# A change to a kernel

A Trainium2 kernel in raw Bass. Each change is traced through the code before it is run; then its result is given, and at the end why.

## The inputs

From the reference program:

~~~python
kernel_name = 'mk_adaln_ffn_d2_seqx_r8_5d3135'
~~~

The reference program's inputs, by name, type and shape:

~~~text
x: float32 [128, 32, 512]
cond_128: float32 [128, 128]
fside_S_0: float32 [32]
L0_cond_W0: float32 [128, 128]
L0_cond_b0: float32 [128]
L0_cond_W1: float32 [128, 128]
L0_cond_b1: float32 [128]
L0_cond_W2: float32 [128, 8]
L0_cond_b2: float32 [8]
L0_cond_weight: float32 [8, 32, 32, 1]
L0_cond_bias_k: float32 [8, 32]
L0_ffn_W_base: float32 [512, 512]
L0_ffn_b_base: float32 [512]
L0_ffn_enc0: float32 [32, 512]
L0_ffn_enc1: float32 [8, 512]
L0_ffn_coefs0: float32 [3, 512, 32]
L0_ffn_coefs1: float32 [3, 512, 8]
L0_ffn_mask0: bool [3, 512, 32]
L0_ffn_mask1: bool [3, 512, 8]
L1_cond_weight: float32 [32, 8, 9]
L1_cond_c_weight: float32 [32, 128]
L1_ffn_w1: float32 [1376, 512]
L1_ffn_w2: float32 [512, 1376]
L1_ffn_w3: float32 [1376, 512]
~~~

## The kernel

This version passes the check below. Parts that the changes do not touch are left out, as marked.

~~~python
import concourse.bass as bass
from concourse import mybir
from contextlib import ExitStack
FP32 = mybir.dt.float32
BF16 = mybir.dt.bfloat16
ALU = mybir.AluOpType
ACT = mybir.ActivationFunctionType
AX = mybir.AxisListType
P = 128
BATCH, CH, H = 128, 32, 512
PH = 4
Q = H // PH
TB = P // CH
TILES = BATCH // TB
KATT = 8
EXPERTS = 3
RANK = 40
GROUPS, TAPS = 4, 9
GC = CH // GROUPS
SLOTS = TAPS + 2 * (PH - 1)
HID = 1376
HK = (HID + P - 1) // P
HL = HID - (HK - 1) * P
CHUNKS = [(0, 464), (464, 464), (928, 448)]
NC = len(CHUNKS)
CW = 464
EGROUPS = [(0, 4), (4, 8), (8, HK)]
EPS = 1e-5
MAGIC = 12582912.0
U1, U2 = 4, 2
STAGE0 = 21
def build(nc, x, condT, w0, b0, w1c, b1, w2c, b2, kw, bias_k, wbT, b_base, enc, coefs, masks, fT,
          convw, cwT, fside, fw1, fw3, fw2, out):
    ctx = ExitStack()
    with ctx:
        def sb(name, shape, dt):
            return ctx.enter_context(nc.sbuf_tensor(name, shape, dt))
        def sem(name):
            return ctx.enter_context(nc.semaphore(name))
        x1_all = sb("x1_all", [P, TILES, H], FP32)
        zq_all = sb("zq_all", [P, TILES, PH, P], BF16)
        up_q = [sb(f"up_q{n}", [P, PH, HID], BF16) for n in range(2)]
        down_q = sb("down_q", [P, HK, H], BF16)
        step = sb("step", [P, TILES], FP32)
        ident = sb("ident", [P, P], FP32)
        wsum = sb("wsum", [P, 3, 2], FP32)
        wtot = sb("wtot", [P, 3, 2], FP32)
        wmean = sb("wmean", [P, 3], FP32)
        whalf = sb("whalf", [P, 2, 3], FP32)
        REGION = 10240
        region = sb("region", [P, REGION], FP32)
        used = [0]
        def cut(n):
            used[0] += n
            assert used[0] <= REGION, used[0]
            return region[:, used[0] - n:used[0]]
        mixw = cut(TILES * P).rearrange("p (t c) -> p t c", t=TILES)
# ... lines 58 to 61 left out
        used[0] = 0
        gate = cut(2 * HID).rearrange("p (s n) -> p s n", s=2)
        g = cut(2 * HID).rearrange("p (s n) -> p s n", s=2)
        gq = cut(2 * HID).rearrange("p (s n) -> p s n", s=2)
        hT = cut(HK * P).bitcast(BF16).rearrange("p (s k c) -> p s k c", s=2, k=HK)
        used[0] = used1
        yT = [sb(f"yT{s}", [P, PH, P], FP32) for s in range(2)]
# ... lines 69 to 76 left out
        neg = sb("neg", [P, HID], BF16)
        ft_sb = x1_all[:, 0:4, :]
        wb_sb = x1_all[:, 4:8, :]
        cf_sb = x1_all[:, 8, 0:EXPERTS * PH * RANK].rearrange("p (e n) -> p e n", e=EXPERTS)
        mcf = x1_all[:, 9, 0:EXPERTS * PH * RANK].rearrange("p (e n) -> p e n", e=EXPERTS)
        cfs = x1_all[:, 10, 0:2 * PH * RANK].rearrange("p (a n) -> p a n", a=2)
        mk_sb = x1_all[:, 11, 0:EXPERTS * PH * RANK // 4].bitcast(mybir.dt.uint8).rearrange("p (e n) -> p e n", e=EXPERTS)
        cond_sb = x1_all[:, 12, 0:BATCH]
        w0_sb = x1_all[:, 12, 128:256]
        w1c_sb = x1_all[:, 12, 256:384]
        h1_sb = x1_all[:, 13, 0:128]
        h2_sb = x1_all[:, 13, 128:256]
        w2c_sb = x1_all[:, 13, 256:264]
        cw_sb = x1_all[:, 13, 264:296]
        b0_sb = x1_all[:, 13, 296:297]
        b1_sb = x1_all[:, 13, 297:298]
        nmax = x1_all[:, 13, 298:299]
        esum = x1_all[:, 13, 299:300]
        einv = x1_all[:, 13, 300:301]
        e_sb = x1_all[:, 13, 304:312]
        att = x1_all[:, 13, 312:320]
        b2_sb = x1_all[0:1, 13, 320:328]
        fs_sb = x1_all[0:1, 13, 328:360]
        ones1 = x1_all[0:1, 13, 384:512]
        enc_sb = x1_all[0:RANK, 14, :]
        g_sb = x1_all[0:RANK, 15, :]
        attT = x1_all[0:KATT, 16, 0:BATCH]
        bk_sb = x1_all[0:KATT, 16, 128:160]
        cbv = x1_all[:, 16, 192:256]
        cbr = x1_all[:, 16, 256:384].rearrange("p (a n) -> p a n", a=2)
        cbs = x1_all[:, 16, 384:480].bitcast(BF16).rearrange("p (k a n) -> p k a n", k=3, a=2)
        kwr = zq_all[0:KATT, 8:24, :, :].rearrange("p t r c -> p (t r c)").bitcast(FP32).rearrange(
            "p (o j i) -> p o j i", o=CH, j=TB)
        bb_sb = x1_all[0:1, 17, :]
        bbr = x1_all[0:1, 18:20, :]
        bbs = x1_all[0:1, 20, :].bitcast(BF16)[:, 0:H]
        bbs2 = x1_all[0:1, 20, :].bitcast(BF16)[:, H:2 * H]
        bbs3 = x1_all[0:1, 19, :].bitcast(BF16)
        bb3 = sb("bb3", [P, H], BF16)
        sel = sb("sel", [P, 2, P], BF16)
        stage = x1_all[:, STAGE0:TILES, :].rearrange("p t n -> p (t n)")[:, 0:PH * HID]
        stage2 = x1_all[:, STAGE0:TILES, :].rearrange("p t n -> p (t n)")[:, 0:HK * H]
        ps = ctx.enter_context(nc.psum_tensor("ps", [P, 8, 512], FP32))
        ld_cond = sem("ld_cond")
        ld_fold = sem("ld_fold")
        ld_wb = sem("ld_wb")
        ld_bb = sem("ld_bb")
        ld_conv = sem("ld_conv")
        ld_rows = sem("ld_rows")
        zeroed = sem("zeroed")
# ... lines 127 to 129 left out
        attT_mm, aggb_mm, aggw_mm = sem("attT_mm"), sem("aggb_mm"), sem("aggw_mm")
        nmax_done, att_done, attT_done, cb_done = sem("nmax_done"), sem("att_done"), sem("attT_done"), sem("cb_done")
        bb_done, cfs_done, g_mm, g_ev = sem("bb_done"), sem("cfs_done"), sem("g_mm"), sem("g_ev")
        weff_mm, weff_ev, mix_ev, ctx_ev = sem("weff_mm"), sem("weff_ev"), sem("mix_ev"), sem("ctx_ev")
        ld_w = sem("ld_w")
        w_abs = sem("w_abs")
        pool0 = sem("pool0")
        w_free = sem("w_free")
        x_loaded = [sem(f"x_loaded{s}") for s in range(U1)]
        shuffled = [sem(f"shuffled{s}") for s in range(2)]
        yT_mm, yT_ev = sem("yT_mm"), sem("yT_ev")
        x1_mm, x1_done = sem("x1_mm"), sem("x1_done")
        z_mm, zmax_done, zmaxT_mm = sem("z_mm"), sem("zmax_done"), sem("zmaxT_mm")
        mraw_done, step_done, scale_done = sem("mraw_done"), sem("step_done"), sem("scale_done")
        srep_mm, srep_done, zs_done, zq_done = sem("srep_mm"), sem("srep_done"), sem("zs_done"), sem("zq_done")
        steps_kept = sem("steps_kept")
        deq_done, rowdeq_done = sem("deq_done"), sem("rowdeq_done")
        up_mm, gate_done, g_done = sem("up_mm"), sem("gate_done"), sem("g_done")
        gmax_done, gstep_done, gscale_done, gdeq_done = sem("gmax_done"), sem("gstep_done"), sem("gscale_done"), sem("gdeq_done")
        gq_done, hT_mm, hT_done = sem("gq_done"), sem("hT_mm"), sem("hT_done")
        down_mm, y_done, stored = sem("down_mm"), sem("y_done"), sem("stored")
        deq = sb("deq", [P, TILES, 2], FP32)
        rowdeq = sb("rowdeq", [P, 2, 2], FP32)
        gst = sb("gst", [P, 2, 4], FP32)
        def mix_copy(copy, half, j):
            src = ps[32 * j:32 * j + 32, 4 * half:4 * half + 4, :].rearrange(
                "p k (o t j) -> p (k o) t j", t=TILES, j=TB)[:, :, :, j]
            dst = mixw[32 * j:32 * j + 32, :, j * CH + 16 * half:j * CH + 16 * half + 16].rearrange("p t o -> p o t")
            return copy(dst, src)
        block = ctx.enter_context(nc.Block())
        @block.sync
        def _(sp):
            for dst, src in ((cond_sb, condT), (w0_sb, w0), (b0_sb, b0), (w1c_sb, w1c), (b1_sb, b1),
                             (w2c_sb, w2c), (b2_sb, b2), (cw_sb, cwT), (fs_sb, fside), (bk_sb, bias_k)):
                sp.dma_start(dst, src).then_inc(ld_cond, 16)
            for j in range(TB):
                sp.dma_start(kwr[:, :, j, :], kw).then_inc(ld_cond, 16)
            sp.dma_start(bb_sb, b_base).then_inc(ld_bb, 16)
            for t in range(U1):
                sp.dma_start(xs[:, t], x[t]).then_inc(x_loaded[t], 16)
            sp.wait_ge(zeroed, 1)
            sp.wait_ge(bb_done, 1)
            for k, part in enumerate((bbs, bbs2, bbs3[:, 0:H])):
                sp.dma_start(bb3[k:k + 1, :], part).then_inc(ld_rows, 16)
            sp.wait_ge(cb_done, 1)
            for a in range(2):
                for k in range(3):
                    sp.dma_start(rows6[3 * a + k:3 * a + k + 1, :].rearrange("p (b o) -> p b o", b=BATCH),
                                 cbs[:, k, a, :]).then_inc(ld_rows, 16)
            def shuffle(k, u):
                d = 2 + u
                s, tile = d % 2, 4 * k + d
                sp.wait_ge(x1_done, tile + 1)
                for b in range(TB):
                    sp.dma_start(x1p[s][:, b, 1:Q + 1],
                                 x1_all[b * CH:(b + 1) * CH, tile, :]).then_inc(shuffled[s], 16)
                if not (isinstance(k, int) and tile + U1 >= TILES):
                    sp.dma_start(xs[:, d % U1], x[tile + U1]).then_inc(x_loaded[d % U1], 16)
            shuffle(0, -2)
            shuffle(0, -1)
            with sp.Fori(0, 6) as k:
                for u in range(U1):
                    shuffle(k, u)
            for u in range(6):
                shuffle(6, u)
            with sp.Fori(0, TILES) as t:
                sp.wait_ge(y_done, t + 1)
                sp.dma_start(out[t], x1_all[:, t, :]).then_inc(stored, 16)
            sp.wait_ge(stored, 16 * TILES)
        @block.gpsimd
        def _(pool):
            n = [0]
            def link(ins):
                n[0] += 1
                ins.then_inc(pool0, 1)
                pool.wait_ge(pool0, n[0])
            nc.gpsimd.memset(bb3[:], 0.0)
            link(nc.gpsimd.memset(rows6, 0.0))
            nc.gpsimd.memset(ones1, 1.0)
            nc.gpsimd.memset(sel[:], 0.0).then_inc(pool0, 1)
            n[0] += 1
            nc.gpsimd.memset(ident[:], 0.0).then_inc(pool0, 1)
            n[0] += 1
            pool.wait_ge(pool0, n[0])
            nc.gpsimd.memset(sel[0:3, 0, :], 1.0)
            link(nc.gpsimd.memset(sel[0:6, 1, :], 1.0))
            nc.gpsimd.memset(sel[0:3, 1, :], 0.0)
            link(nc.gpsimd.affine_select(out=ident[:], in_=ident[:], compare_op=ALU.not_equal, fill=1.0,
                                         base=0, pattern=[[-1, P]], channel_multiplier=1))
            link(nc.gpsimd.memset(toep[:], 0.0))
            nc.gpsimd.memset(mixw, 0.0)
            nc.gpsimd.memset(x1p[0][:], 0.0)
            nc.gpsimd.memset(x1p[1][:], 0.0)
            link(nc.gpsimd.memset(wsum[:], 0.0))
            nc.gpsimd.nop().then_inc(zeroed, 1)
            for w in range(3):
                pool.wait_ge(w_abs, 2 * (w + 1))
                link(nc.gpsimd.partition_all_reduce(wtot[:, w, :], wsum[:, w, :], P, bass.bass_isa.ReduceOp.add))
                link(nc.gpsimd.tensor_tensor(wmean[:, w:w + 1], wtot[:, w, 0:1], wtot[:, w, 1:2], ALU.add))
                link(nc.gpsimd.tensor_scalar(wmean[:, w:w + 1], wmean[:, w:w + 1], 1.0 / (H * HID), EPS,
                                             ALU.mult, ALU.max))
                link(nc.gpsimd.tensor_scalar(whalf[:, 0, w:w + 1], wmean[:, w:w + 1], 0.5, None, ALU.mult))
                link(nc.gpsimd.tensor_scalar(whalf[:, 1, w:w + 1], wmean[:, w:w + 1], -0.5, None, ALU.mult))
                if w < 2:
                    parts = [(P, stage[:, r * HID:(r + 1) * HID], up_q[w][:, r, :], HID) for r in range(PH)]
                else:
                    parts = [(P, stage2[:, 2 * c * H:2 * (c + 1) * H],
                              down_q[:, 2 * c:2 * c + 2, :].rearrange("p k n -> p (k n)"), 2 * H)
                             for c in range((HK - 1) // 2)]
                    parts.append((HL, stage2[0:HL, (HK - 1) * H:HK * H], down_q[0:HL, HK - 1, :], H))
                for rows, src, dst, width in parts:
                    link(nc.gpsimd.tensor_scalar(neg[0:rows, 0:width], src, whalf[0:rows, 1, w:w + 1], None, ALU.is_lt))
                    link(nc.gpsimd.tensor_scalar(dst, src, whalf[0:rows, 0, w:w + 1], None, ALU.is_gt))
                    last = nc.gpsimd.tensor_tensor(dst, dst, neg[0:rows, 0:width], ALU.subtract)
                    link(last)
                nc.gpsimd.nop().then_inc(w_free, 1)
        @block.scalar
        def _(act):
            act.dma_start(cf_sb, coefs).then_inc(ld_fold, 16)
            act.dma_start(mk_sb, masks).then_inc(ld_fold, 16)
            act.dma_start(ft_sb, fT).then_inc(ld_fold, 16)
            act.dma_start(enc_sb, enc).then_inc(ld_fold, 16)
            act.dma_start(wb_sb, wbT).then_inc(ld_wb, 16)
            act.wait_ge(ld_cond, 16 * 14)
            act.wait_ge(h1_mm, 1)
            nc.scalar.activation(h1_sb, ps[:, 6, 0:BATCH], ACT.Gelu, bias=b0_sb).then_inc(h1_act, 1)
            act.wait_ge(h2_mm, 1)
            nc.scalar.activation(h2_sb, ps[:, 6, 128:256], ACT.Gelu, bias=b1_sb).then_inc(h2_act, 1)
            act.wait_ge(zeroed, 1)
            for r in range(PH):
                for gr in range(GROUPS):
                    p0 = gr * GC * PH + r
                    act.dma_start(toep[p0:p0 + (GC - 1) * PH + 1:PH, PH - 1 + r:PH - 1 + r + TAPS, gr * GC:(gr + 1) * GC],
                                  convw[gr]).then_inc(ld_conv, 16)
            act.wait_ge(nmax_done, 1)
            nc.scalar.activation(e_sb, ps[:, 7, 0:KATT], ACT.Exp, bias=nmax, accum_out=esum).then_inc(exp_act, 1)
            for half in range(2):
                act.wait_ge(aggw_mm, half + 1)
                for j in (2, 3):
                    mix_copy(nc.scalar.copy, half, j).then_inc(mix_ev, 1)
            for w, src in enumerate((fw1, fw3, fw2)):
                if w:
                    act.wait_ge(w_free, w)
                if w < 2:
                    for r in range(PH):
                        act.dma_start(stage[:, r * HID:(r + 1) * HID], src[:, r, :]).then_inc(ld_w, 16)
                    act.wait_ge(ld_w, 16 * PH * (w + 1))
                    nc.scalar.activation(up_q[w][:].rearrange("p r n -> p (r n)"), stage, ACT.Abs,
                                         accum_out=wsum[:, w, 0:1]).then_inc(w_abs, 2)
                else:
                    full = (HK - 1) * P
                    act.dma_start(stage2[:, 0:(HK - 1) * H].rearrange("p (k n) -> p k n", n=H),
                                  src[0:full, :].rearrange("(k p) n -> p k n", p=P)).then_inc(ld_w, 16)
                    act.dma_start(stage2[0:HL, (HK - 1) * H:HK * H], src[full:HID, :]).then_inc(ld_w, 16)
                    act.wait_ge(ld_w, 16 * (2 * PH + 2))
                    nc.scalar.activation(down_q[:, 0:HK - 1, :].rearrange("p k n -> p (k n)"),
                                         stage2[:, 0:(HK - 1) * H], ACT.Abs, accum_out=wsum[:, 2, 0:1]).then_inc(w_abs, 1)
                    nc.scalar.activation(down_q[0:HL, HK - 1, :], stage2[0:HL, (HK - 1) * H:HK * H], ACT.Abs,
                                         accum_out=wsum[0:HL, 2, 1:2]).then_inc(w_abs, 1)
            def silu(k, u, c):
                t = 2 * k + u
                c0, width = CHUNKS[c]
                bank = 2 * ((NC * u + c) % 2)
                act.wait_ge(up_mm, NC * t + c + 1)
                if c == 0:
                    act.wait_ge(rowdeq_done, t + 1)
                nc.scalar.activation(gate[:, u, c0:c0 + width], ps[:, bank, 0:width], ACT.Silu,
                                     scale=rowdeq[:, u, 0:1]).then_inc(gate_done, 1)
            def evacuate(k, u):
                t = 2 * k + u
                s = u % 2
                for e, (k0, k1) in enumerate(EGROUPS):
                    act.wait_ge(hT_mm, NC * t + e + 1)
                    if e == 0 and not (isinstance(k, int) and t < 2):
                        act.wait_ge(down_mm, t - 1)
                    rows = [(P, k0, k1)] if k1 < HK else [(P, k0, k1 - 1), (HL, k1 - 1, k1)]
                    for p, a, b in rows:
                        ins = nc.scalar.activation(
                            hT[0:p, s, a:b, :].rearrange("p k c -> p (k c)"),
                            ps[0:p, 4 + e, (a - k0) * P:(b - k0) * P], ACT.Copy, bias=-MAGIC)
                    ins.then_inc(hT_done, 1)
            def act_step(k, u, first=False):
                silu(k, u, 0)
                silu(k, u, 1)
                if not first:
                    evacuate(*((k, 0) if u else (k - 1, 1)))
                silu(k, u, 2)
# ... lines 317 to 323 left out
        def _(dve):
            n = [0]
            def link(ins):
                n[0] += 1
                ins.then_inc(dve0, 1)
                dve.wait_ge(dve0, n[0])
            V = nc.vector
            dve.wait_ge(ld_bb, 16)
            link(V.tensor_copy(bbs, bb_sb))
            link(V.tensor_tensor(bbr[:, 0, :], bb_sb, bbs, ALU.subtract))
            link(V.tensor_copy(bbs2, bbr[:, 0, :]))
            link(V.tensor_tensor(bbr[:, 0, :], bbr[:, 0, :], bbs2, ALU.subtract))
            V.tensor_copy(bbs3[:, 0:H], bbr[:, 0, :]).then_inc(bb_done, 1)
            dve.wait_ge(ld_fold, 64)
            link(V.tensor_tensor(mcf, cf_sb, mk_sb, ALU.mult))
# ... lines 339 to 359 left out
            link(V.tensor_tensor(cbr[:, :, CH:2 * CH], cbr[:, :, 0:CH], cbs[:, 1], ALU.subtract))
            V.tensor_copy(cbs[:, 2], cbr[:, :, CH:2 * CH]).then_inc(cb_done, 1)
            dve.wait_ge(zeroed, 1)
            for half in range(2):
                dve.wait_ge(aggw_mm, half + 1)
                for j in (0, 1):
                    mix_copy(V.tensor_copy, half, j).then_inc(mix_ev, 1)
            dve.wait_ge(ld_rows, 16 * 9)
            def absmax_z(k, d):
                t = 4 * k + d
                dve.wait_ge(z_mm, t + 1)
                V.tensor_reduce(zmax[:].rearrange("p (b c) -> p b c", b=TB),
                                ps[:, 4 + d % 2, :].rearrange("p (b r c) -> p b c r", b=TB, r=PH),
                                AX.X, ALU.max, apply_absolute_value=True).then_inc(zmax_done, 1)
# ... lines 374 to 382 left out
            def add_residual(k, d):
                t = 4 * k + d
                dve.wait_ge(x1_mm, t + 1)
                V.tensor_tensor(x1_all[:, t, :], ps[:, 2 + d % 2, :],
                                xs[:, d % U1].rearrange("p r q -> p (r q)"), ALU.add).then_inc(x1_done, 1)
            def evac_y(k, d):
                t = 4 * k + d
                dve.wait_ge(yT_mm, t + 1)
                V.tensor_copy(yT[d % 2][:].rearrange("p r c -> p (r c)"), ps[:, d % 2, :]).then_inc(yT_ev, 1)
# ... lines 392 to 431 left out
            def row_factors(k, u):
                t = 2 * k + u
                V.tensor_copy(rowdeq[:, u, :], deq[:, t, :]).then_inc(rowdeq_done, 1)
            def gated(k, u, c):
# ... lines 436 to 438 left out
                if c == 0:
                    dve.wait_ge(rowdeq_done, t + 1)
                dve.wait_ge(gate_done, NC * t + c + 1)
                if c == 0 and not (isinstance(k, int) and t < 2):
                    dve.wait_ge(gq_done, t - 1)
                V.scalar_tensor_tensor(g[:, u, c0:c0 + width], ps[:, bank, 0:width], rowdeq[:, u, 1:2],
                                       gate[:, u, c0:c0 + width], ALU.mult, ALU.mult).then_inc(g_done, 1)
            def quantise_g(k, u):
                t = 2 * k + u
                dve.wait_ge(g_done, NC * (t + 1))
                V.tensor_reduce(gst[:, u, 0:1], g[:, u, :], AX.X, ALU.max, apply_absolute_value=True).then_inc(gmax_done, 1)
                dve.wait_ge(gmax_done, t + 1)
                V.tensor_scalar(gst[:, u, 1:2], gst[:, u, 0:1], EPS, 1.0 / 127.0, ALU.max, ALU.mult).then_inc(gstep_done, 1)
                dve.wait_ge(gstep_done, t + 1)
                V.reciprocal(gst[:, u, 2:3], gst[:, u, 1:2]).then_inc(gscale_done, 1)
                dve.wait_ge(gscale_done, t + 1)
                if not (isinstance(k, int) and t < 2):
                    dve.wait_ge(hT_mm, NC * (t - 1))
                V.tensor_scalar(gq[:, u, :], g[:, u, :], gst[:, u, 2:3], MAGIC, ALU.mult, ALU.add).then_inc(gq_done, 1)
                V.tensor_scalar(gst[:, u, 3:4], gst[:, u, 1:2], wmean[:, 2:3], None, ALU.mult).then_inc(gdeq_done, 1)
            def finish(k, u):
                t = 2 * k + u
                dve.wait_ge(down_mm, t + 1)
                dve.wait_ge(gdeq_done, t + 1)
                V.scalar_tensor_tensor(x1_all[:, t, :], ps[:, 7, :], gst[:, u, 3:4], x1_all[:, t, :],
                                       ALU.mult, ALU.add).then_inc(y_done, 1)
            def dve_step2(k, u, first=False, last=False):
                for c in range(NC):
                    gated(k, u, c)
                if not last:
                    row_factors(*((k + 1, 0) if u else (k, 1)))
                quantise_g(k, u)
                if not first:
                    finish(*((k, 0) if u else (k - 1, 1)))
# ... lines 473 to 481 left out
        @block.tensor
        def _(pe):
            mm = nc.tensor.matmul
            pe.wait_ge(ld_cond, 16 * 14)
            mm(ps[:, 6, 0:BATCH], w0_sb, cond_sb, start=True, stop=True).then_inc(h1_mm, 1)
            pe.wait_ge(zeroed, 1)
            mm(ps[:, 5, CH:2 * CH], cond_sb, cw_sb, start=True, stop=False)
            mm(ps[:, 5, CH:2 * CH], ones1, fs_sb, start=False, stop=True).then_inc(ctx_mm, 1)
            pe.wait_ge(h1_act, 1)
            mm(ps[:, 6, 128:256], w1c_sb, h1_sb, start=True, stop=True).then_inc(h2_mm, 1)
            pe.wait_ge(cfs_done, 1)
            pe.wait_ge(ld_fold, 64)
# ... lines 494 to 501 left out
            for r in range(PH):
                mm(ps[:, r, :], enc_sb[:, r * Q:(r + 1) * Q], g_sb, start=True, stop=True).then_inc(weff_mm, 1)
            pe.wait_ge(att_done, 1)
            nc.tensor.transpose(ps[0:KATT, 7, 128:256], att, ident[:]).then_inc(attT_mm, 1)
            pe.wait_ge(attT_done, 1)
            mm(ps[:, 5, 0:CH], attT, bk_sb, start=True, stop=True).then_inc(aggb_mm, 1)
            pe.wait_ge(weff_ev, PH)
            pe.wait_ge(cb_done, 1)
            for o in range(CH):
                last = mm(ps[:, o // 4, (o % 4) * BATCH:(o % 4 + 1) * BATCH],
                          kwr[:, o].rearrange("p j i -> p (j i)"), attT, start=True, stop=True)
                if o % 16 == 15:
                    last.then_inc(aggw_mm, 1)
            pe.wait_ge(mix_ev, 8)
            pe.wait_ge(ld_rows, 16 * 9)
            pe.wait_ge(ld_conv, 16 * PH * GROUPS)
            def mix(k, d):
                t = 4 * k + d
                o = ps[:, d % 2, :]
                pe.wait_ge(x_loaded[d % U1], 16 * (k + d // U1 + 1))
                if not (isinstance(k, int) and t < 2):
                    pe.wait_ge(yT_ev, t - 1)
                rows = rows6[:, bass.ds(t * P, P)].rearrange("p (one c) -> p one c", one=1).to_broadcast([P, PH, P])
                mm(o, sel[:, 0, :], rows, start=True, stop=False)
                for r in range(PH):
                    last = mm(o[:, r * P:(r + 1) * P], xs[:, d % U1, r, :], mixw[:, t, :],
                              start=False, stop=(r == PH - 1))
                last.then_inc(yT_mm, 1)
# ... lines 530 to 553 left out
            def transpose_max(k, d):
                t = 4 * k + d
                pe.wait_ge(zmax_done, t + 1)
                nc.tensor.transpose(ps[:, 6 + d % 2, 0:P], zmax[:], ident[:]).then_inc(zmaxT_mm, 1)
# ... lines 558 to 596 left out
            def transpose_g(k, u):
                t = 2 * k + u
                pe.wait_ge(gq_done, t + 1)
                for e, (k0, k1) in enumerate(EGROUPS):
                    if not (isinstance(k, int) and t < 1):
                        pe.wait_ge(hT_done, NC * (t - 1) + e + 1)
                    for c in range(k0, k1):
                        w = P if c < HK - 1 else HL
                        last = nc.tensor.transpose(ps[0:w, 4 + e, (c - k0) * P:(c - k0 + 1) * P],
                                                   gq[:, u, c * P:c * P + w], ident[:])
                    last.then_inc(hT_mm, 1)
            def down(k, u):
                t = 2 * k + u
                if not (isinstance(k, int) and t < 1):
                    pe.wait_ge(y_done, t)
                for e, (k0, k1) in enumerate(EGROUPS):
                    pe.wait_ge(hT_done, NC * t + e + 1)
                    for c in range(k0, k1):
                        w = P if c < HK - 1 else HL
                        last = mm(ps[:, 7, :], hT[0:w, u, c, :], down_q[0:w, c, :],
                                  start=(c == 0), stop=(c == HK - 1))
                last.then_inc(down_mm, 1)
            def pe_step2(k, u, first=False):
                before = (k, 0) if u else (k - 1, 1)
                up(k, u, 0)
                up(k, u, 1)
                if not first:
                    transpose_g(*before)
                up(k, u, 2)
                if not first:
                    down(*before)
# ... lines 628 to 634 left out
def fourier():
    import numpy as np
    n = np.arange(H)
    f = np.zeros((H, H))
    f[0] = np.sqrt(H) / H
    for k in range(1, (H - 1) // 2 + 1):
        angle = 2 * np.pi * ((k * n) % H) / H
        f[2 * k - 1] = np.sqrt(H / 2.0) * 2 / H * np.cos(angle)
        f[2 * k] = np.sqrt(H / 2.0) * 2 / H * np.sin(angle)
    f[H - 1] = np.sqrt(H) / H * np.where(n % 2, -1.0, 1.0)
    return (f * 0.5).astype(np.float32)
def kernel(**inputs):
# ... lines 647 to 650 left out
    def phase(m):
        return m.reshape(m.shape[:-1] + (Q, PH)).swapaxes(-1, -2).reshape(m.shape)
    def chunked(m):
        return m.reshape(-1, P, m.shape[-1]).transpose(1, 0, 2)
    def per_expert(c0, c1):
        c = np.concatenate([c0, c1], axis=-1)
        return c.reshape(EXPERTS, PH, P, RANK).transpose(2, 0, 1, 3).reshape(P, EXPERTS, PH * RANK)
    arrays = {
        "x": phase(a["x"]).reshape(TILES, P, PH, Q),
        "condT": a["cond_128"].T,
        "w0": a["L0_cond_W0"], "b0": a["L0_cond_b0"].reshape(P, 1),
        "w1c": a["L0_cond_W1"], "b1": a["L0_cond_b1"].reshape(P, 1),
        "w2c": a["L0_cond_W2"], "b2": a["L0_cond_b2"].reshape(1, KATT),
        "kw": a["L0_cond_weight"].reshape(KATT, CH, CH), "bias_k": a["L0_cond_bias_k"],
        "wbT": chunked(phase(phase(a["L0_ffn_W_base"]).T)),
        "b_base": phase(a["L0_ffn_b_base"]).reshape(1, H),
        "enc": phase(np.concatenate([a["L0_ffn_enc0"], a["L0_ffn_enc1"]])),
        "coefs": per_expert(a["L0_ffn_coefs0"], a["L0_ffn_coefs1"]),
        "masks": per_expert(a["L0_ffn_mask0"], a["L0_ffn_mask1"]),
        "fT": chunked(phase(fourier())),
        "convw": a["L1_cond_weight"].reshape(GROUPS, GC, GC, TAPS)[..., ::-1].transpose(0, 2, 3, 1),
        "cwT": a["L1_cond_c_weight"].T, "fside": a["fside_S_0"].reshape(1, CH),
        "fw1": a["L1_ffn_w1"].T.reshape(Q, PH, HID), "fw3": a["L1_ffn_w3"].T.reshape(Q, PH, HID),
        "fw2": phase(a["L1_ffn_w2"].T),
    }
    nc = bacc.Bacc("TRN2", target_bir_lowering=False, num_devices=1)
    feeds, args = {}, []
    for name, m in arrays.items():
        feeds["in_" + name] = np.ascontiguousarray(m)
        args.append(nc.dram_tensor("in_" + name, m.shape, mybir.dt.from_np(m.dtype), kind="ExternalInput").ap())
    args.append(nc.dram_tensor("out", (TILES, P, H), FP32, kind="ExternalOutput").ap())
# ... lines 682 to 686 left out
~~~

## The check

Each version is built for the chip and then run in the instruction-level simulator with its race detector on. The run must end, and the outputs must be finite and agree with the reference within bounds. A version can fail by a data race, a semaphore race, a deadlock, NaN or inf, wrong values, a read of memory that it has not written, or a refusal by the build. The simulator fills memory that was never written with NaN and refuses most reads of bytes that still belong to an earlier tile.

## Change 1, to the kernel above

~~~diff
--- before.py
+++ after.py
@@ -25,12 +25,13 @@
 NC = len(CHUNKS)
 CW = 464
 EGROUPS = [(0, 4), (4, 8), (8, HK)]
+COND_OPS = 3 * P + KATT + CH + 2
+COND_ROWS = H + CH + KATT
 EPS = 1e-5
 MAGIC = 12582912.0
 U1, U2 = 4, 2
 STAGE0 = 21
-def build(nc, x, condT, w0, b0, w1c, b1, w2c, b2, kw, bias_k, wbT, b_base, enc, coefs, masks, fT,
-          convw, cwT, fside, fw1, fw3, fw2, out):
+def build(nc, x, cond_ops, cond_rows, expert_ops, wbT, enc, coefs, masks, fT, convw, fw1, fw3, fw2, out):
     ctx = ExitStack()
     with ctx:
         def sb(name, shape, dt):
@@ -43,6 +44,7 @@
         down_q = sb("down_q", [P, HK, H], BF16)
         step = sb("step", [P, TILES], FP32)
         ident = sb("ident", [P, P], FP32)
+        identb = sb("identb", [P, P], BF16)
         wsum = sb("wsum", [P, 3, 2], FP32)
         wtot = sb("wtot", [P, 3, 2], FP32)
         wmean = sb("wmean", [P, 3], FP32)
@@ -62,7 +64,8 @@
         used[0] = 0
         gate = cut(2 * HID).rearrange("p (s n) -> p s n", s=2)
         g = cut(2 * HID).rearrange("p (s n) -> p s n", s=2)
-        gq = cut(2 * HID).rearrange("p (s n) -> p s n", s=2)
+        gmag = cut(HID)
+        gq = cut(HID).bitcast(BF16).rearrange("p (s n) -> p s n", s=2)
         hT = cut(HK * P).bitcast(BF16).rearrange("p (s k c) -> p s k c", s=2, k=HK)
         used[0] = used1
         yT = [sb(f"yT{s}", [P, PH, P], FP32) for s in range(2)]
@@ -77,50 +80,50 @@
         neg = sb("neg", [P, HID], BF16)
         ft_sb = x1_all[:, 0:4, :]
         wb_sb = x1_all[:, 4:8, :]
-        cf_sb = x1_all[:, 8, 0:EXPERTS * PH * RANK].rearrange("p (e n) -> p e n", e=EXPERTS)
-        mcf = x1_all[:, 9, 0:EXPERTS * PH * RANK].rearrange("p (e n) -> p e n", e=EXPERTS)
+        cf_sb = x1_all[:, 9, 0:EXPERTS * PH * RANK].rearrange("p (e n) -> p e n", e=EXPERTS)
+        mcf = x1_all[:, 8, 0:EXPERTS * PH * RANK].rearrange("p (e n) -> p e n", e=EXPERTS)
         cfs = x1_all[:, 10, 0:2 * PH * RANK].rearrange("p (a n) -> p a n", a=2)
-        mk_sb = x1_all[:, 11, 0:EXPERTS * PH * RANK // 4].bitcast(mybir.dt.uint8).rearrange("p (e n) -> p e n", e=EXPERTS)
-        cond_sb = x1_all[:, 12, 0:BATCH]
-        w0_sb = x1_all[:, 12, 128:256]
-        w1c_sb = x1_all[:, 12, 256:384]
+        mk_sb = x1_all[:, 15, H // 2:H // 2 + EXPERTS * PH * RANK // 4].bitcast(mybir.dt.uint8).rearrange("p (e n) -> p e n", e=EXPERTS)
+        co_sb = x1_all[:, 12, 0:COND_OPS]
+        cond_sb, w0_sb, w1c_sb = (co_sb[:, n * P:(n + 1) * P] for n in range(3))
+        w2c_sb = co_sb[:, 3 * P:3 * P + KATT]
+        cw_sb = co_sb[:, 3 * P + KATT:3 * P + KATT + CH]
+        b0_sb = co_sb[:, COND_OPS - 2:COND_OPS - 1]
+        b1_sb = co_sb[:, COND_OPS - 1:COND_OPS]
         h1_sb = x1_all[:, 13, 0:128]
         h2_sb = x1_all[:, 13, 128:256]
-        w2c_sb = x1_all[:, 13, 256:264]
-        cw_sb = x1_all[:, 13, 264:296]
-        b0_sb = x1_all[:, 13, 296:297]
-        b1_sb = x1_all[:, 13, 297:298]
         nmax = x1_all[:, 13, 298:299]
         esum = x1_all[:, 13, 299:300]
         einv = x1_all[:, 13, 300:301]
         e_sb = x1_all[:, 13, 304:312]
         att = x1_all[:, 13, 312:320]
-        b2_sb = x1_all[0:1, 13, 320:328]
-        fs_sb = x1_all[0:1, 13, 328:360]
         ones1 = x1_all[0:1, 13, 384:512]
+        cr_sb = x1_all[0:1, 17:19, :].rearrange("p a n -> p (a n)")[:, 0:COND_ROWS]
+        bb_sb, fs_sb, b2_sb = cr_sb[:, 0:H], cr_sb[:, H:H + CH], cr_sb[:, H + CH:COND_ROWS]
         enc_sb = x1_all[0:RANK, 14, :]
-        g_sb = x1_all[0:RANK, 15, :]
+        g_sb = x1_all[0:RANK, 11, :]
         attT = x1_all[0:KATT, 16, 0:BATCH]
-        bk_sb = x1_all[0:KATT, 16, 128:160]
+        eo_sb = zq_all[0:KATT, 8:13, :, :].rearrange("p t r c -> p (t r c)").bitcast(FP32)[:, 0:CH * CH + CH]
+        kw_sb = eo_sb[:, 0:CH * CH]
+        bk_sb = eo_sb[:, CH * CH:CH * CH + CH]
         cbv = x1_all[:, 16, 192:256]
         cbr = x1_all[:, 16, 256:384].rearrange("p (a n) -> p a n", a=2)
         cbs = x1_all[:, 16, 384:480].bitcast(BF16).rearrange("p (k a n) -> p k a n", k=3, a=2)
-        kwr = zq_all[0:KATT, 8:24, :, :].rearrange("p t r c -> p (t r c)").bitcast(FP32).rearrange(
-            "p (o j i) -> p o j i", o=CH, j=TB)
-        bb_sb = x1_all[0:1, 17, :]
-        bbr = x1_all[0:1, 18:20, :]
+        bbr = x1_all[0:1, 19:20, :]
         bbs = x1_all[0:1, 20, :].bitcast(BF16)[:, 0:H]
         bbs2 = x1_all[0:1, 20, :].bitcast(BF16)[:, H:2 * H]
-        bbs3 = x1_all[0:1, 19, :].bitcast(BF16)
+        bbs3 = x1_all[0:1, 15, :].bitcast(BF16)
         bb3 = sb("bb3", [P, H], BF16)
         sel = sb("sel", [P, 2, P], BF16)
         stage = x1_all[:, STAGE0:TILES, :].rearrange("p t n -> p (t n)")[:, 0:PH * HID]
         stage2 = x1_all[:, STAGE0:TILES, :].rearrange("p t n -> p (t n)")[:, 0:HK * H]
         ps = ctx.enter_context(nc.psum_tensor("ps", [P, 8, 512], FP32))
+        gT = ps[:, 4:6, :].rearrange("p k n -> p (k n)").bitcast(BF16)
         ld_cond = sem("ld_cond")
         ld_fold = sem("ld_fold")
         ld_wb = sem("ld_wb")
-        ld_bb = sem("ld_bb")
+        ld_rows1 = sem("ld_rows1")
+        ld_exp = sem("ld_exp")
         ld_conv = sem("ld_conv")
         ld_rows = sem("ld_rows")
         zeroed = sem("zeroed")
@@ -134,6 +137,9 @@
         ld_w = sem("ld_w")
         w_abs = sem("w_abs")
         pool0 = sem("pool0")
+        w_half = sem("w_half")
+        w_sign = sem("w_sign")
+        w_above = sem("w_above")
         w_free = sem("w_free")
         x_loaded = [sem(f"x_loaded{s}") for s in range(U1)]
         shuffled = [sem(f"shuffled{s}") for s in range(2)]
@@ -143,28 +149,34 @@
         mraw_done, step_done, scale_done = sem("mraw_done"), sem("step_done"), sem("scale_done")
         srep_mm, srep_done, zs_done, zq_done = sem("srep_mm"), sem("srep_done"), sem("zs_done"), sem("zq_done")
         steps_kept = sem("steps_kept")
+        gpart_done = sem("gpart_done")
         deq_done, rowdeq_done = sem("deq_done"), sem("rowdeq_done")
         up_mm, gate_done, g_done = sem("up_mm"), sem("gate_done"), sem("g_done")
         gmax_done, gstep_done, gscale_done, gdeq_done = sem("gmax_done"), sem("gstep_done"), sem("gscale_done"), sem("gdeq_done")
-        gq_done, hT_mm, hT_done = sem("gq_done"), sem("hT_mm"), sem("hT_done")
+        gmag_done, gq_done, hT_mm, hT_done = sem("gmag_done"), sem("gq_done"), sem("hT_mm"), sem("hT_done")
         down_mm, y_done, stored = sem("down_mm"), sem("y_done"), sem("stored")
         deq = sb("deq", [P, TILES, 2], FP32)
         rowdeq = sb("rowdeq", [P, 2, 2], FP32)
+        gmax = sb("gmax", [P, NC], FP32)
         gst = sb("gst", [P, 2, 4], FP32)
-        def mix_copy(copy, half, j):
-            src = ps[32 * j:32 * j + 32, 4 * half:4 * half + 4, :].rearrange(
-                "p k (o t j) -> p (k o) t j", t=TILES, j=TB)[:, :, :, j]
-            dst = mixw[32 * j:32 * j + 32, :, j * CH + 16 * half:j * CH + 16 * half + 16].rearrange("p t o -> p o t")
+        def weight_parts(w):
+            if w < 2:
+                return [(P, stage[:, r * HID:(r + 1) * HID], up_q[w][:, r, :], HID) for r in range(PH)]
+            parts = [(P, stage2[:, 2 * c * H:2 * (c + 1) * H],
+                      down_q[:, 2 * c:2 * c + 2, :].rearrange("p k n -> p (k n)"), 2 * H)
+                     for c in range((HK - 1) // 2)]
+            return parts + [(HL, stage2[0:HL, (HK - 1) * H:HK * H], down_q[0:HL, HK - 1, :], H)]
+        def mix_copy(copy, oq, j):
+            src = ps[CH * oq:CH * oq + CH, 0:2, :].rearrange("p k n -> p (k n)").rearrange(
+                "p (g t j) -> p g t j", t=TILES, j=TB)[:, :, :, j]
+            dst = mixw[CH * j:CH * j + CH, :, j * CH + oq:(j + 1) * CH:4].rearrange("p t g -> p g t")
             return copy(dst, src)
         block = ctx.enter_context(nc.Block())
         @block.sync
         def _(sp):
-            for dst, src in ((cond_sb, condT), (w0_sb, w0), (b0_sb, b0), (w1c_sb, w1c), (b1_sb, b1),
-                             (w2c_sb, w2c), (b2_sb, b2), (cw_sb, cwT), (fs_sb, fside), (bk_sb, bias_k)):
-                sp.dma_start(dst, src).then_inc(ld_cond, 16)
-            for j in range(TB):
-                sp.dma_start(kwr[:, :, j, :], kw).then_inc(ld_cond, 16)
-            sp.dma_start(bb_sb, b_base).then_inc(ld_bb, 16)
+            sp.dma_start(co_sb, cond_ops).then_inc(ld_cond, 16)
+            sp.dma_start(cr_sb, cond_rows).then_inc(ld_rows1, 16)
+            sp.dma_start(eo_sb, expert_ops).then_inc(ld_exp, 16)
             for t in range(U1):
                 sp.dma_start(xs[:, t], x[t]).then_inc(x_loaded[t], 16)
             sp.wait_ge(zeroed, 1)
@@ -217,11 +229,13 @@
             link(nc.gpsimd.affine_select(out=ident[:], in_=ident[:], compare_op=ALU.not_equal, fill=1.0,
                                          base=0, pattern=[[-1, P]], channel_multiplier=1))
             link(nc.gpsimd.memset(toep[:], 0.0))
+            link(nc.gpsimd.tensor_copy(identb[:], ident[:]))
             nc.gpsimd.memset(mixw, 0.0)
             nc.gpsimd.memset(x1p[0][:], 0.0)
             nc.gpsimd.memset(x1p[1][:], 0.0)
             link(nc.gpsimd.memset(wsum[:], 0.0))
             nc.gpsimd.nop().then_inc(zeroed, 1)
+            above = 0
             for w in range(3):
                 pool.wait_ge(w_abs, 2 * (w + 1))
                 link(nc.gpsimd.partition_all_reduce(wtot[:, w, :], wsum[:, w, :], P, bass.bass_isa.ReduceOp.add))
@@ -230,27 +244,51 @@
                                              ALU.mult, ALU.max))
                 link(nc.gpsimd.tensor_scalar(whalf[:, 0, w:w + 1], wmean[:, w:w + 1], 0.5, None, ALU.mult))
                 link(nc.gpsimd.tensor_scalar(whalf[:, 1, w:w + 1], wmean[:, w:w + 1], -0.5, None, ALU.mult))
-                if w < 2:
-                    parts = [(P, stage[:, r * HID:(r + 1) * HID], up_q[w][:, r, :], HID) for r in range(PH)]
-                else:
-                    parts = [(P, stage2[:, 2 * c * H:2 * (c + 1) * H],
-                              down_q[:, 2 * c:2 * c + 2, :].rearrange("p k n -> p (k n)"), 2 * H)
-                             for c in range((HK - 1) // 2)]
-                    parts.append((HL, stage2[0:HL, (HK - 1) * H:HK * H], down_q[0:HL, HK - 1, :], H))
-                for rows, src, dst, width in parts:
+                nc.gpsimd.nop().then_inc(w_half, 1)
+                for rows, src, dst, width in weight_parts(w):
                     link(nc.gpsimd.tensor_scalar(neg[0:rows, 0:width], src, whalf[0:rows, 1, w:w + 1], None, ALU.is_lt))
-                    link(nc.gpsimd.tensor_scalar(dst, src, whalf[0:rows, 0, w:w + 1], None, ALU.is_gt))
-                    last = nc.gpsimd.tensor_tensor(dst, dst, neg[0:rows, 0:width], ALU.subtract)
-                    link(last)
+                    above += 1
+                    pool.wait_ge(w_above, above)
+                    link(nc.gpsimd.tensor_tensor(dst, dst, neg[0:rows, 0:width], ALU.subtract))
                 nc.gpsimd.nop().then_inc(w_free, 1)
         @block.scalar
         def _(act):
+            def weight_load(w):
+                src = (fw1, fw3, fw2)[w]
+                if w < 2:
+                    for r in range(PH):
+                        act.dma_start(stage[:, r * HID:(r + 1) * HID], src[:, r, :]).then_inc(ld_w, 16)
+                else:
+                    full = (HK - 1) * P
+                    act.dma_start(stage2[:, 0:(HK - 1) * H].rearrange("p (k n) -> p k n", n=H),
+                                  src[0:full, :].rearrange("(k p) n -> p k n", p=P)).then_inc(ld_w, 16)
+                    act.dma_start(stage2[0:HL, (HK - 1) * H:HK * H], src[full:HID, :]).then_inc(ld_w, 16)
+            def weight_sum(w):
+                if w < 2:
+                    act.wait_ge(ld_w, 16 * PH * (w + 1))
+                    nc.scalar.activation(up_q[w][:].rearrange("p r n -> p (r n)"), stage, ACT.Abs,
+                                         accum_out=wsum[:, w, 0:1]).then_inc(w_abs, 2)
+                else:
+                    act.wait_ge(ld_w, 16 * (2 * PH + 2))
+                    nc.scalar.activation(down_q[:, 0:HK - 1, :].rearrange("p k n -> p (k n)"),
+                                         stage2[:, 0:(HK - 1) * H], ACT.Abs, accum_out=wsum[:, 2, 0:1]).then_inc(w_abs, 1)
+                    nc.scalar.activation(down_q[0:HL, HK - 1, :], stage2[0:HL, (HK - 1) * H:HK * H], ACT.Abs,
+                                         accum_out=wsum[0:HL, 2, 1:2]).then_inc(w_abs, 1)
+            def weight_signs(w):
+                act.wait_ge(w_half, w + 1)
+                for rows, src, dst, width in weight_parts(w):
+                    nc.scalar.activation(dst, src, ACT.Sign, bias=whalf[0:rows, 1, w:w + 1]).then_inc(w_sign, 1)
+                    signs[0] += 1
+                    act.wait_ge(w_sign, signs[0])
+                    nc.scalar.activation(dst, dst, ACT.Relu).then_inc(w_above, 1)
+            signs = [0]
             act.dma_start(cf_sb, coefs).then_inc(ld_fold, 16)
             act.dma_start(mk_sb, masks).then_inc(ld_fold, 16)
             act.dma_start(ft_sb, fT).then_inc(ld_fold, 16)
             act.dma_start(enc_sb, enc).then_inc(ld_fold, 16)
             act.dma_start(wb_sb, wbT).then_inc(ld_wb, 16)
-            act.wait_ge(ld_cond, 16 * 14)
+            weight_load(0)
+            act.wait_ge(ld_cond, 16)
             act.wait_ge(h1_mm, 1)
             nc.scalar.activation(h1_sb, ps[:, 6, 0:BATCH], ACT.Gelu, bias=b0_sb).then_inc(h1_act, 1)
             act.wait_ge(h2_mm, 1)
@@ -263,29 +301,17 @@
                                   convw[gr]).then_inc(ld_conv, 16)
             act.wait_ge(nmax_done, 1)
             nc.scalar.activation(e_sb, ps[:, 7, 0:KATT], ACT.Exp, bias=nmax, accum_out=esum).then_inc(exp_act, 1)
-            for half in range(2):
-                act.wait_ge(aggw_mm, half + 1)
+            act.wait_ge(aggw_mm, 1)
+            for oq in range(4):
                 for j in (2, 3):
-                    mix_copy(nc.scalar.copy, half, j).then_inc(mix_ev, 1)
-            for w, src in enumerate((fw1, fw3, fw2)):
-                if w:
-                    act.wait_ge(w_free, w)
+                    mix_copy(nc.scalar.copy, oq, j).then_inc(mix_ev, 1)
+            weight_sum(0)
+            for w in range(3):
+                weight_signs(w)
                 if w < 2:
-                    for r in range(PH):
-                        act.dma_start(stage[:, r * HID:(r + 1) * HID], src[:, r, :]).then_inc(ld_w, 16)
-                    act.wait_ge(ld_w, 16 * PH * (w + 1))
-                    nc.scalar.activation(up_q[w][:].rearrange("p r n -> p (r n)"), stage, ACT.Abs,
-                                         accum_out=wsum[:, w, 0:1]).then_inc(w_abs, 2)
-                else:
-                    full = (HK - 1) * P
-                    act.dma_start(stage2[:, 0:(HK - 1) * H].rearrange("p (k n) -> p k n", n=H),
-                                  src[0:full, :].rearrange("(k p) n -> p k n", p=P)).then_inc(ld_w, 16)
-                    act.dma_start(stage2[0:HL, (HK - 1) * H:HK * H], src[full:HID, :]).then_inc(ld_w, 16)
-                    act.wait_ge(ld_w, 16 * (2 * PH + 2))
-                    nc.scalar.activation(down_q[:, 0:HK - 1, :].rearrange("p k n -> p (k n)"),
-                                         stage2[:, 0:(HK - 1) * H], ACT.Abs, accum_out=wsum[:, 2, 0:1]).then_inc(w_abs, 1)
-                    nc.scalar.activation(down_q[0:HL, HK - 1, :], stage2[0:HL, (HK - 1) * H:HK * H], ACT.Abs,
-                                         accum_out=wsum[0:HL, 2, 1:2]).then_inc(w_abs, 1)
+                    act.wait_ge(w_free, w + 1)
+                    weight_load(w + 1)
+                    weight_sum(w + 1)
             def silu(k, u, c):
                 t = 2 * k + u
                 c0, width = CHUNKS[c]
@@ -304,9 +330,8 @@
                         act.wait_ge(down_mm, t - 1)
                     rows = [(P, k0, k1)] if k1 < HK else [(P, k0, k1 - 1), (HL, k1 - 1, k1)]
                     for p, a, b in rows:
-                        ins = nc.scalar.activation(
-                            hT[0:p, s, a:b, :].rearrange("p k c -> p (k c)"),
-                            ps[0:p, 4 + e, (a - k0) * P:(b - k0) * P], ACT.Copy, bias=-MAGIC)
+                        ins = nc.scalar.copy(hT[0:p, s, a:b, :].rearrange("p k c -> p (k c)"),
+                                             gT[0:p, a * P:b * P])
                     ins.then_inc(hT_done, 1)
             def act_step(k, u, first=False):
                 silu(k, u, 0)
@@ -328,7 +353,7 @@
                 ins.then_inc(dve0, 1)
                 dve.wait_ge(dve0, n[0])
             V = nc.vector
-            dve.wait_ge(ld_bb, 16)
+            dve.wait_ge(ld_rows1, 16)
             link(V.tensor_copy(bbs, bb_sb))
             link(V.tensor_tensor(bbr[:, 0, :], bb_sb, bbs, ALU.subtract))
             link(V.tensor_copy(bbs2, bbr[:, 0, :]))
@@ -360,10 +385,10 @@
             link(V.tensor_tensor(cbr[:, :, CH:2 * CH], cbr[:, :, 0:CH], cbs[:, 1], ALU.subtract))
             V.tensor_copy(cbs[:, 2], cbr[:, :, CH:2 * CH]).then_inc(cb_done, 1)
             dve.wait_ge(zeroed, 1)
-            for half in range(2):
-                dve.wait_ge(aggw_mm, half + 1)
+            dve.wait_ge(aggw_mm, 1)
+            for oq in range(4):
                 for j in (0, 1):
-                    mix_copy(V.tensor_copy, half, j).then_inc(mix_ev, 1)
+                    mix_copy(V.tensor_copy, oq, j).then_inc(mix_ev, 1)
             dve.wait_ge(ld_rows, 16 * 9)
             def absmax_z(k, d):
                 t = 4 * k + d
@@ -443,10 +468,13 @@
                     dve.wait_ge(gq_done, t - 1)
                 V.scalar_tensor_tensor(g[:, u, c0:c0 + width], ps[:, bank, 0:width], rowdeq[:, u, 1:2],
                                        gate[:, u, c0:c0 + width], ALU.mult, ALU.mult).then_inc(g_done, 1)
+                dve.wait_ge(g_done, NC * t + c + 1)
+                V.tensor_reduce(gmax[:, c:c + 1], g[:, u, c0:c0 + width], AX.X, ALU.max,
+                                apply_absolute_value=True).then_inc(gpart_done, 1)
             def quantise_g(k, u):
                 t = 2 * k + u
-                dve.wait_ge(g_done, NC * (t + 1))
-                V.tensor_reduce(gst[:, u, 0:1], g[:, u, :], AX.X, ALU.max, apply_absolute_value=True).then_inc(gmax_done, 1)
+                dve.wait_ge(gpart_done, NC * (t + 1))
+                V.tensor_reduce(gst[:, u, 0:1], gmax[:], AX.X, ALU.max).then_inc(gmax_done, 1)
                 dve.wait_ge(gmax_done, t + 1)
                 V.tensor_scalar(gst[:, u, 1:2], gst[:, u, 0:1], EPS, 1.0 / 127.0, ALU.max, ALU.mult).then_inc(gstep_done, 1)
                 dve.wait_ge(gstep_done, t + 1)
@@ -454,13 +482,15 @@
                 dve.wait_ge(gscale_done, t + 1)
                 if not (isinstance(k, int) and t < 2):
                     dve.wait_ge(hT_mm, NC * (t - 1))
-                V.tensor_scalar(gq[:, u, :], g[:, u, :], gst[:, u, 2:3], MAGIC, ALU.mult, ALU.add).then_inc(gq_done, 1)
+                V.tensor_scalar(gmag, g[:, u, :], gst[:, u, 2:3], MAGIC, ALU.mult, ALU.add).then_inc(gmag_done, 1)
+                dve.wait_ge(gmag_done, t + 1)
+                V.tensor_scalar(gq[:, u, :], gmag, MAGIC, None, ALU.subtract).then_inc(gq_done, 1)
                 V.tensor_scalar(gst[:, u, 3:4], gst[:, u, 1:2], wmean[:, 2:3], None, ALU.mult).then_inc(gdeq_done, 1)
             def finish(k, u):
                 t = 2 * k + u
                 dve.wait_ge(down_mm, t + 1)
                 dve.wait_ge(gdeq_done, t + 1)
-                V.scalar_tensor_tensor(x1_all[:, t, :], ps[:, 7, :], gst[:, u, 3:4], x1_all[:, t, :],
+                V.scalar_tensor_tensor(x1_all[:, t, :], ps[:, 6 + u, :], gst[:, u, 3:4], x1_all[:, t, :],
                                        ALU.mult, ALU.add).then_inc(y_done, 1)
             def dve_step2(k, u, first=False, last=False):
                 for c in range(NC):
@@ -482,9 +512,10 @@
         @block.tensor
         def _(pe):
             mm = nc.tensor.matmul
-            pe.wait_ge(ld_cond, 16 * 14)
+            pe.wait_ge(ld_cond, 16)
             mm(ps[:, 6, 0:BATCH], w0_sb, cond_sb, start=True, stop=True).then_inc(h1_mm, 1)
             pe.wait_ge(zeroed, 1)
+            pe.wait_ge(ld_rows1, 16)
             mm(ps[:, 5, CH:2 * CH], cond_sb, cw_sb, start=True, stop=False)
             mm(ps[:, 5, CH:2 * CH], ones1, fs_sb, start=False, stop=True).then_inc(ctx_mm, 1)
             pe.wait_ge(h1_act, 1)
@@ -504,15 +535,14 @@
             pe.wait_ge(att_done, 1)
             nc.tensor.transpose(ps[0:KATT, 7, 128:256], att, ident[:]).then_inc(attT_mm, 1)
             pe.wait_ge(attT_done, 1)
+            pe.wait_ge(ld_exp, 16)
             mm(ps[:, 5, 0:CH], attT, bk_sb, start=True, stop=True).then_inc(aggb_mm, 1)
-            pe.wait_ge(weff_ev, PH)
-            pe.wait_ge(cb_done, 1)
-            for o in range(CH):
-                last = mm(ps[:, o // 4, (o % 4) * BATCH:(o % 4 + 1) * BATCH],
-                          kwr[:, o].rearrange("p j i -> p (j i)"), attT, start=True, stop=True)
-                if o % 16 == 15:
-                    last.then_inc(aggw_mm, 1)
-            pe.wait_ge(mix_ev, 8)
+            pe.wait_ge(weff_ev, 2)
+            for o4 in range(CH // 4):
+                last = mm(ps[:, o4 // 4, (o4 % 4) * BATCH:(o4 % 4 + 1) * BATCH],
+                          kw_sb[:, o4 * P:(o4 + 1) * P], attT, start=True, stop=True)
+            last.then_inc(aggw_mm, 1)
+            pe.wait_ge(mix_ev, 16)
             pe.wait_ge(ld_rows, 16 * 9)
             pe.wait_ge(ld_conv, 16 * PH * GROUPS)
             def mix(k, d):
@@ -602,18 +632,17 @@
                         pe.wait_ge(hT_done, NC * (t - 1) + e + 1)
                     for c in range(k0, k1):
                         w = P if c < HK - 1 else HL
-                        last = nc.tensor.transpose(ps[0:w, 4 + e, (c - k0) * P:(c - k0 + 1) * P],
-                                                   gq[:, u, c * P:c * P + w], ident[:])
+                        last = nc.tensor.transpose(gT[0:w, c * P:(c + 1) * P], gq[:, u, c * P:c * P + w], identb[:])
                     last.then_inc(hT_mm, 1)
             def down(k, u):
                 t = 2 * k + u
-                if not (isinstance(k, int) and t < 1):
-                    pe.wait_ge(y_done, t)
+                if not (isinstance(k, int) and t < 2):
+                    pe.wait_ge(y_done, t - 1)
                 for e, (k0, k1) in enumerate(EGROUPS):
                     pe.wait_ge(hT_done, NC * t + e + 1)
                     for c in range(k0, k1):
                         w = P if c < HK - 1 else HL
-                        last = mm(ps[:, 7, :], hT[0:w, u, c, :], down_q[0:w, c, :],
+                        last = mm(ps[:, 6 + u, :], hT[0:w, u, c, :], down_q[0:w, c, :],
                                   start=(c == 0), stop=(c == HK - 1))
                 last.then_inc(down_mm, 1)
             def pe_step2(k, u, first=False):
@@ -657,19 +686,17 @@
         return c.reshape(EXPERTS, PH, P, RANK).transpose(2, 0, 1, 3).reshape(P, EXPERTS, PH * RANK)
     arrays = {
         "x": phase(a["x"]).reshape(TILES, P, PH, Q),
-        "condT": a["cond_128"].T,
-        "w0": a["L0_cond_W0"], "b0": a["L0_cond_b0"].reshape(P, 1),
-        "w1c": a["L0_cond_W1"], "b1": a["L0_cond_b1"].reshape(P, 1),
-        "w2c": a["L0_cond_W2"], "b2": a["L0_cond_b2"].reshape(1, KATT),
-        "kw": a["L0_cond_weight"].reshape(KATT, CH, CH), "bias_k": a["L0_cond_bias_k"],
+        "cond_ops": np.concatenate([a["cond_128"].T, a["L0_cond_W0"], a["L0_cond_W1"], a["L0_cond_W2"],
+                                    a["L1_cond_c_weight"].T, a["L0_cond_b0"].reshape(P, 1),
+                                    a["L0_cond_b1"].reshape(P, 1)], axis=1),
+        "cond_rows": np.concatenate([phase(a["L0_ffn_b_base"]), a["fside_S_0"], a["L0_cond_b2"]]).reshape(1, COND_ROWS),
+        "expert_ops": np.concatenate([a["L0_cond_weight"].reshape(KATT, CH * CH), a["L0_cond_bias_k"]], axis=1),
         "wbT": chunked(phase(phase(a["L0_ffn_W_base"]).T)),
-        "b_base": phase(a["L0_ffn_b_base"]).reshape(1, H),
         "enc": phase(np.concatenate([a["L0_ffn_enc0"], a["L0_ffn_enc1"]])),
         "coefs": per_expert(a["L0_ffn_coefs0"], a["L0_ffn_coefs1"]),
         "masks": per_expert(a["L0_ffn_mask0"], a["L0_ffn_mask1"]),
         "fT": chunked(phase(fourier())),
         "convw": a["L1_cond_weight"].reshape(GROUPS, GC, GC, TAPS)[..., ::-1].transpose(0, 2, 3, 1),
-        "cwT": a["L1_cond_c_weight"].T, "fside": a["fside_S_0"].reshape(1, CH),
         "fw1": a["L1_ffn_w1"].T.reshape(Q, PH, HID), "fw3": a["L1_ffn_w3"].T.reshape(Q, PH, HID),
         "fw2": phase(a["L1_ffn_w2"].T),
     }
~~~

### Trace

1. Hunks in order.
- `COND_OPS` = 426 and `COND_ROWS` = 552; the `build` signature is packed.
- `identb` is new. `gmag` is new, and `gq` becomes bf16 in `region`.
- Tiles 8 to 20 of `x1_all` are re-laid; `eo_sb` sits in `zq_all` 8:13.
- `gT` is a bf16 view of PSUM banks 4 and 5.
- Semaphores `ld_rows1`, `ld_exp`, `w_half`, `w_sign`, `w_above`, `gpart_done`, `gmag_done` and buffer `gmax` are new.
- `mix_copy` reads banks 0:2 by `oq`; `mix_ev` now counts to 16.
- Pool shares weight quantisation with ScalarE (Sign, Relu); `weight_load(0)` moves early.
- ScalarE evacuates from `gT`; VectorE takes partial maxima and subtracts `MAGIC`.
- TensorE changes its loads, expert matmuls, g transposes and down banks (`6 + u`). Host arrays are packed.

2. Space. `gmag` plus `gq` take 2*HID words, exactly what the old `gq` took. `identb` adds 256 bytes and `gmax` 12. Growth is small.

3. Aliases in `x1_all`.
- `co_sb` uses 426 of 512 columns of tile 12. `cr_sb` uses tile 17 and 40 columns of tile 18. `bbr` is tile 19.
- `bbs3[:, 0:H]` occupies fp32 columns 0..255 of tile 15, and `mk_sb` starts at 256 with 120 columns, so they are disjoint. `g_sb` moves to tile 11, which `mk_sb` left.
- `stage` is 5504 columns from tile 21, ending inside tile 31, so the early load touches no printed setup alias.
- `eo_sb` needs 1056 fp32 and five tiles give 1280.

4. Who waits for the packed loads? `ld_cond` now gets one increment of 16, and both ScalarE and TensorE wait for 16. `fs_sb` and `b2_sb` come with `ld_rows1`; TensorE has `pe.wait_ge(ld_rows1, 16)` before the `ones1, fs_sb` matmul. `bk_sb` and `kw_sb` are guarded by `pe.wait_ge(ld_exp, 16)`. The row order b_base, fside, b2 matches the slices. Closed.

5. Expert matmuls. For o4 = 0, columns 0..127 of `kw_sb` are o = 0..3, i = 0..31, so output partition is 32*oq + i with o = 4*o4 + oq. For o4 = 7 the output is bank 1, columns 384..511. The source splits as g = o4, t, j. The destination `j * CH + oq:(j + 1) * CH:4` has eight columns, j*32 + oq + 4g. Values and counts agree. Each engine makes 8 copies, 16 in all, matching `pe.wait_ge(mix_ev, 16)`. `weff_ev >= 2` frees banks 0 and 1 provided the evacuation runs in r order; those lines are left out.

6. Do the two copying engines still use different quadrants? Before, the source was `ps[32 * j...]`: VectorE had j 0, 1 (partitions 0..63), ScalarE j 2, 3 (64..127). Now `src = ps[CH * oq:CH * oq + CH, 0:2, :]` does not select its quadrant by j. Both engines wait on `aggw_mm` 1 and walk oq = 0..3. ScalarE copies (0,2),(0,3) while VectorE may copy (0,0),(0,1), all on banks 0 and 1, partitions 0..31. No semaphore orders them. The Trainium skill's PSUM page counts two engines reading one bank and quadrant together as a collision, even on disjoint columns. VectorE may arrive later because of its setup work, so overlap here depends on timing. This stays open as a fault.

7. Weight ternarisation. Sign(src - half) then Relu gives 1 exactly where src > half, else 0. Pool writes `neg`, waits `w_above`, and subtracts. The parts number 4, 4 and 6 on both sides; `above` and `signs` each end at 14. ScalarE waits `w_half` before reading `whalf`; Pool's `link` waits precede that nop. `weight_load(w + 1)` follows `w_free` w + 1, which follows all Pool reads and, through `w_above`, ScalarE's reads. For w = 0 the chain weight_sum, w_abs, w_half, signs, w_free has no cycle. Closed.

8. Partial maxima. At t = 0, `gpart_done` reaches 3 and the reduction waits for 3; at t = 5 it waits for 18. `gmax` is reused by tile t + 1 only after `gmax_done` t + 1 was waited for. The three chunks cover 464 + 464 + 448 = 1376. Closed.

9. `gmag` has one slot. Write at tile t, read by the `gq` op under `gmag_done` t + 1. The next write comes after tile t's `gdeq_done` op and after tile t + 1's chunks, each of which waits for its own `g_done`. The skill calls the VectorE queue strict FIFO and says the next op waits for the pipe to drain, and those waited-for ops sit behind the reader. `gq` reuse is covered by `hT_mm` NC*(t - 1), which completes tile t - 2's transposes. Rounding to an integer of magnitude at most 127 is exact in bf16.

10. Transpose operands. Input `gq`, `identb` and output `gT` are all bf16; runs are 128 long and even, starting on 4-byte boundaries. The last chunk has w = 96 rows. The dtype rules hold. Where does each chunk land? A bank is 2048 bytes, so 1024 bf16. Chunks 0..7 fill bank 4; chunks 8..10 go to bank 5.

11. Therefore EGROUPS (0,4) and (4,8) now share bank 4, where formerly `4 + e` gave each its own bank. Run tile 0: TensorE writes chunks 0..3, its last transpose makes `hT_mm` 1, and ScalarE's `act.wait_ge(hT_mm, NC * t + e + 1)` opens. ScalarE reads bank 4 bytes 0..1023 on all partitions. TensorE proceeds to e = 1; for t = 0 it has no `hT_done` wait, so it writes bank 4 bytes 1024..2047 at once.

12. Does a later wait close this? At t = 1, e = 1 the wait is `hT_done >= NC * 0 + 2`, the previous tile. At t = 10 it is 29, again tile 9. Nothing makes group 1 wait for tile t's evacuation of group 0. ScalarE sits right behind the increment whenever its `silu` work is done. A TensorE write and a ScalarE read of the same bank and quadrants are thus unordered. The bytes differ, but the PSUM page requires guarding by bank and quadrant, not address. This is a bank conflict offered on each tile.

13. Down banks: tile 0 uses bank 6, tile 1 bank 7. At t = 2 the wait `y_done >= 1` covers finish of tile 0. `finish` reads `6 + u` to match. Evacuation still waits `down_mm` t - 1 before reusing `hT`. Closed, with no added cycle.

14. Weighing. Arithmetic, counts and aliases close. Two PSUM bank overlaps remain: ScalarE against VectorE in `mix_copy`, and TensorE against ScalarE in bank 4 through `gT`. The first is met earlier; the second recurs on each tile. The expectation is a reported bank conflict, with some doubt over whether accesses at disjoint bytes are reported.

Verdict before the run: it fails with a data race (chance of passing: 36 in 100).

### Result

The version failed with a data race.

~~~text
PsumBankConflict: PSUM bank conflict (core 0): Activation READ(ps) and the earlier DVE READ(ps) both use PSUM bank 0, partitions 0-31, and nothing orders them: the earlier instruction is DVE instruction #25 and engine Activation is only synchronized with DVE instructions through #15.
Prior Instruction I-694 : DVE TensorCopy out=[dt.float32@region_set+327712:[[10240, 32], [4, 8], [128, 32]]] in=[dt.float32@ps_set+1:[[4096, 32], [4, 256]]]  update:S[mix_ev]++1
Current Instruction I-470 : ACT TensorCopy wait:S[aggw_mm]>=1 out=[dt.float32@region_set+655424:[[10240, 32], [4, 8], [128, 32]]] in=[dt.float32@ps_set+2:[[4096, 32], [4, 256]]]  update:S[mix_ev]++1
~~~

## Trying a fix

Step 6 found this. DVE instruction #25 is the (oq 0, j 1) copy, `ps_set+1`, and the Activation copy at `ps_set+2` is (oq 0, j 2); both read bank 0, partitions 0-31, after `aggw_mm`. A repair can separate the accesses by quadrant or bank, or order them; step 11's bank 4 overlap through `gT` needs the same.

~~~diff
--- before.py
+++ after.py
@@ -25,5 +25,6 @@
 NC = len(CHUNKS)
 CW = 464
-EGROUPS = [(0, 4), (4, 8), (8, HK)]
+EGROUPS = [(0, 8), (8, HK)]
+NE = len(EGROUPS)
 COND_OPS = 3 * P + KATT + CH + 2
 COND_ROWS = H + CH + KATT
@@ -303,5 +304,7 @@
             nc.scalar.activation(e_sb, ps[:, 7, 0:KATT], ACT.Exp, bias=nmax, accum_out=esum).then_inc(exp_act, 1)
             act.wait_ge(aggw_mm, 1)
-            for oq in range(4):
+            for oq in (2, 3, 0, 1):
+                if oq == 0:
+                    act.wait_ge(mix_ev, 8)
                 for j in (2, 3):
                     mix_copy(nc.scalar.copy, oq, j).then_inc(mix_ev, 1)
@@ -326,5 +329,5 @@
                 s = u % 2
                 for e, (k0, k1) in enumerate(EGROUPS):
-                    act.wait_ge(hT_mm, NC * t + e + 1)
+                    act.wait_ge(hT_mm, NE * t + e + 1)
                     if e == 0 and not (isinstance(k, int) and t < 2):
                         act.wait_ge(down_mm, t - 1)
@@ -388,4 +391,6 @@
             dve.wait_ge(aggw_mm, 1)
             for oq in range(4):
+                if oq == 2:
+                    dve.wait_ge(mix_ev, 8)
                 for j in (0, 1):
                     mix_copy(V.tensor_copy, oq, j).then_inc(mix_ev, 1)
@@ -482,5 +487,5 @@
                 dve.wait_ge(gscale_done, t + 1)
                 if not (isinstance(k, int) and t < 2):
-                    dve.wait_ge(hT_mm, NC * (t - 1))
+                    dve.wait_ge(hT_mm, NE * (t - 1))
                 V.tensor_scalar(gmag, g[:, u, :], gst[:, u, 2:3], MAGIC, ALU.mult, ALU.add).then_inc(gmag_done, 1)
                 dve.wait_ge(gmag_done, t + 1)
@@ -630,5 +635,5 @@
                 for e, (k0, k1) in enumerate(EGROUPS):
                     if not (isinstance(k, int) and t < 1):
-                        pe.wait_ge(hT_done, NC * (t - 1) + e + 1)
+                        pe.wait_ge(hT_done, NE * (t - 1) + e + 1)
                     for c in range(k0, k1):
                         w = P if c < HK - 1 else HL
@@ -640,5 +645,5 @@
                     pe.wait_ge(y_done, t - 1)
                 for e, (k0, k1) in enumerate(EGROUPS):
-                    pe.wait_ge(hT_done, NC * t + e + 1)
+                    pe.wait_ge(hT_done, NE * t + e + 1)
                     for c in range(k0, k1):
                         w = P if c < HK - 1 else HL
~~~

VectorE copies quadrants 0, 1 while ScalarE copies 2, 3. Each adds four, so `mix_ev` reaches 8 only when both have finished; then they swap, ending at 16. Later increments are ordered after the eight counted ones. The g groups now match banks 4 and 5, with every printed `hT_mm` and `hT_done` count at two per tile. The remaining risk is a left-out line that counts three, or another hidden bank overlap; passing is more likely than not. Chance of passing: 80 in 100.

The patched version passed the check.

The run confirms that the patched version passes; it was not run on a chip. It cures both overlaps by ordering them. The wait for 8 makes VectorE and ScalarE meet halfway, where each now waits for the slower one. The two-group `EGROUPS` gives up evacuating chunks 0 to 3 while chunks 4 to 7 are transposed. No run tested the `EGROUPS` hunks alone, so they are not proven needed.

## Why change 1 failed

The rule is in both the message and the Trainium skill's PSUM page: two engines must not access one bank and quadrant at once, reads against reads included. In the kernel before, `ps[32 * j:32 * j + 32, ...]` put the engines on partitions 0-63 and 64-127, so the same split by `j` was safe. On a chip, copies that overlap in time raise `PSUM_COLLISION` and mostly return wrong data. Whether these two would overlap there was not run.

The trace in hindsight. The forecast before the run was right, and step 6 decided it. The result settles that read-read overlap on disjoint columns is reported.

Steps 10 to 12 argued a second fault, `gT` groups 0 and 1 sharing bank 4. The first run stopped earlier, and the patched version mended both places at once, so no run shows it.

Recounted: 426, 552, 5504, 14 parts, 16 copies, waits 29 and 18 all hold. Step 5's use of `weff_ev >= 2` rested on left-out lines, and the "no printed setup alias" of step 3 speaks for the printed lines alone.

To carry over. When a PSUM layout change puts a different index on the partition axis (here `oq` in place of `j`), recheck how the work is split between engines: where two engines access one bank and 32-partition quadrant, reads and writes alike, their accesses must be ordered, even if the columns are disjoint.
